# A change to a kernel

A Trainium2 kernel in raw Bass. Each change is traced through the code before it is run; then its result is given, and at the end why.

## The inputs

From the reference program:

~~~python
kernel_name = 'mk_xattn_ffn_d4_seqx_r8_6cdb69'
~~~

The reference program's inputs, by name, type and shape:

~~~text
x: float32 [64, 64, 128]
ctx_2048: float32 [64, 64, 256]
mask_BxS2_fk1: float32 [64, 64]
mask_BxS2_if0: int32 [64, 64]
L0_xattn_W_src: float32 [256, 256]
L0_xattn_b_src: float32 [256]
L0_xattn_W_tgt: float32 [128, 128]
L0_xattn_b_tgt: float32 [128]
L0_xattn_W_out: float32 [128, 256]
L0_xattn_b_out: float32 [128]
L0_ffn_w_router: float32 [128, 8]
L0_ffn_b_router: float32 [8]
L0_ffn_w1: float32 [8, 128, 512]
L0_ffn_b1: float32 [8, 512]
L0_ffn_w2: float32 [8, 512, 128]
L0_ffn_b2: float32 [8, 128]
L1_xattn_Wq: float32 [128, 1024]
L1_xattn_Wkv: float32 [256, 2048]
L1_xattn_null_kv: float32 [2, 64]
L1_xattn_Wout: float32 [1024, 128]
L1_xattn_ln_scale: float32 [128]
L1_xattn_ln_bias: float32 [128]
L1_ffn_Wg: float32 [128, 8]
L1_ffn_W1: float32 [8, 128, 176]
L1_ffn_W2: float32 [8, 128, 176]
L1_ffn_W3: float32 [8, 176, 128]
L1_ffn_Ws1: float32 [128, 352]
L1_ffn_Ws2: float32 [128, 352]
L1_ffn_Ws3: float32 [352, 128]
L2_xattn_W_in: float32 [128, 128]
L2_xattn_b_in: float32 [128]
L2_xattn_g_res: float32 [128]
L2_xattn_g_init: float32 [256]
L2_ffn_router_w: float32 [8, 128]
L2_ffn_router_b: float32 [8]
L2_ffn_gate_w: float32 [8, 128, 256]
L2_ffn_up_w: float32 [8, 128, 256]
L2_ffn_down_w: float32 [8, 256, 128]
L3_xattn_w_qkv: float32 [384, 128]
L3_xattn_w_proj: float32 [128, 128]
L3_xattn_b_proj: float32 [128]
L3_ffn_Wr: float32 [128, 8]
L3_ffn_br: float32 [8]
L3_ffn_W1: float32 [8, 128, 256]
L3_ffn_b1: float32 [8, 256]
L3_ffn_W2: float32 [8, 256, 128]
L3_ffn_b2: float32 [8, 128]
~~~

## The kernel

This version passes the check below. Parts that the changes do not touch are left out, as marked.

~~~python
from contextlib import ExitStack
import concourse.bass as bass
import numpy as np
from concourse import mybir
F32 = mybir.dt.float32
BF16 = mybir.dt.bfloat16
I32 = mybir.dt.int32
ALU = mybir.AluOpType
ACT = mybir.ActivationFunctionType
AX = mybir.AxisListType.X
P = 128
B, S, D, CTX = 64, 64, 128, 256
TILES = B * S // P
GT = 4
GROUPS = TILES // GT
# ... lines 16 to 22 stand in the diff
                 for engine in by_engine for name in by_engine[engine]}
        self.done = named
        self.semaphores = {engine: [named[name] for name in by_engine[engine]] for engine in by_engine}
        self.values = {name: HEADROOM for name in named}
    def at(self):
        return dict(self.values)
    def phase_ends(self, counts, default):
        for name in self.values:
            self.values[name] += counts.get(name, default)
class Link:
    def __init__(self, eng, semaphore, value):
        self.eng, self.semaphore, self.value = eng, semaphore, value
    def __call__(self, instruction):
        self.value = self.value + 1
        instruction.then_inc(self.semaphore, 1)
        self.eng.wait_ge(self.semaphore, self.value)
class Core:
    def __init__(self, nc, ctx):
        self.nc, self.ctx = nc, ctx
        self.x = self.sb("x_tok", [P, TILES, D])
        self.mean_var = self.sb("mean_var", [P, TILES, 2])
        self.rstd = self.sb("rstd", [P, TILES])
        self.ident = self.sb("ident", [P, P])
        self.ctx_loads = 0
    def sb(self, name, shape, dt=F32):
        return self.ctx.enter_context(self.nc.sbuf_tensor(name, shape, dt))
# ... lines 49 to 72 left out
    return isinstance(g, int) and g in which
def experts_phase(core, cfg, io, loaded, out=None):
    nc = core.nc
    n, per = cfg.chunks, cfg.per
    done, at = core.expert_signals.done, core.expert_signals.at()
    with ExitStack() as local:
        def sb(name, shape, dt=F32):
            return local.enter_context(nc.sbuf_tensor(f"{cfg.tag}_{name}", shape, dt))
        def pb(name, shape):
            return local.enter_context(nc.psum_tensor(f"{cfg.tag}_{name}", shape, F32))
        xn = sb("xn", [P, 2, GT, D])
        xt = sb("xt", [P, 2, GN])
# ... lines 85 to 102 left out
        stats = sb("stats", [P, GT, 6])
        mv = sb("mv", [P, GT, 2])
# ... lines 105 to 107 left out
        y_ps = pb("y_ps", [P, GN])
# ... lines 109 to 111 left out
        def _(pe):
            def turn_x(g, buf):
                pe.wait_ge(done["normed"], at["normed"] + g + 1)
                pe.wait_ge(done["x_updated"], at["x_updated"] + g - 2)
                for t in range(GT):
                    mm = nc.tensor.transpose(side[:, t * P:(t + 1) * P], xn[:, buf, t, :], core.ident[:, :])
                mm.then_inc(done["x_turned"], 1)
            def logits(g, buf):
                pe.wait_ge(done["xt_ready"], at["xt_ready"] + g + 1)
# ... lines 121 to 138 left out
            def project(g, buf, c):
                k = g * n + c
                pe.wait_ge(done["activated"], at["activated"] + k - 1)
                nc.tensor.matmul(g_ps[:, c % 2, :], io["w_in"][:, c * P:(c + 1) * P], xt[:, buf, :],
                                 start=True, stop=True).then_inc(done["projected"], 1)
# ... lines 144 to 189 left out
        def _(act_eng):
            def xt_out(g, buf):
                act_eng.wait_ge(done["x_turned"], at["x_turned"] + g + 1)
                nc.scalar.activation(xt[:, buf, :], side[:, :], ACT.Copy).then_inc(done["xt_ready"], 1)
# ... lines 194 to 234 left out
        def _(dve):
# ... lines 236 to 238 left out
            def norm(g, buf):
# ... lines 240 to 320 left out
            def weight(g, c):
# ... lines 322 to 324 left out
                if cfg.gated:
                    dve.wait_ge(done["up_projected"], at["up_projected"] + k + 1)
                    dve.wait_ge(done["weighted"], at["weighted"] + k)
                    V.tensor_tensor(prod[:, :], got, u_ps[:, c % 2, :], ALU.mult).then_inc(done["gated"], 1)
# ... lines 329 to 349 left out
            V.tensor_scalar(std[:, :], core.mean_var[:, :, 1], LN_EPS, None, ALU.add).then_inc(done["std_in"], 1)
# ... lines 351 to 355 left out
            V.reciprocal(core.rstd[:, :], std[:, :]).then_inc(done["rstd"], 1)
            dve.wait_ge(done["rstd"], at["rstd"] + 1)
# ... lines 358 to 375 left out
    counts = {"projected": GROUPS * n, "activated": GROUPS * n, "weighted": GROUPS * n, "summed": GROUPS * n,
              "spread": GROUPS * cfg.spreads, "route_step": GROUPS * cfg.route_steps,
              "update_step": GROUPS * UPDATE_STEPS, "std_in": 1, "std": 1, "rstd": 1, "cleared": 1,
# ... lines 379 to 381 left out
EXPERT_SIGNALS = {
    "PE": ("x_turned", "logits", "w_turned", "y_turned", "projected", "up_projected", "spread", "summed"),
    "ACT": ("xt_ready", "fn_ready", "y_out", "activated", "std"),
    "DVE": ("normed", "routed", "parts_ready", "x_updated", "gated", "weighted", "std_in", "rstd",
# ... lines 386 to 388 left out
HD0 = D // H0
PAIRS0 = H0 // 2
MASKED = -1e30
def over_tiles(eng, body):
    body(0, 0, 0)
    body(1, 1, 0)
    with eng.Fori(1, TILES // 2 - 1) as pair:
        body(pair * 2, 0, pair)
        body(pair * 2 + 1, 1, pair)
    body(TILES - 2, 0, TILES // 2 - 1)
    body(TILES - 1, 1, TILES // 2 - 1)
# ... lines 400 to 405 stand in the diff
    done, at = core.attention_signals.done, core.attention_signals.at()
    ctx_dram = core.dram["ctx_t"]
    k0 = core.ctx_loads
    def body(j, buf, pair):
        sp.wait_ge(done["v_projected"], at["v_projected"] + j - 1)
        src = ctx_dram[:, bass.ds(j, 1), :, :].rearrange("p j h t -> p (j h) t")
        if copies == 1:
            sp.dma_start(bufs[:, buf, :, :], src).then_inc(core.ctx_in[buf], 16)
            return
        src = src.rearrange("p h (b s) -> p (h b) s", b=2)
        for i in range(copies):
            sp.dma_start(bufs[:, buf, :, i, :], src).then_inc(core.ctx_in[buf], 16)
    over_tiles(sp, body)
    core.ctx_loads = k0 + copies * TILES // 2
def new_rstd(core, std, act_eng=None, dve=None):
    nc, done, at = core.nc, core.attention_signals.done, core.attention_signals.at()
# ... lines 422 to 424 left out
    if dve is not None:
        nc.vector.tensor_scalar(std[:, :], core.mean_var[:, :, 1], LN_EPS, None, ALU.add)\
            .then_inc(done["std_in"], 1)
        dve.wait_ge(done["std"], at["std"] + 1)
        nc.vector.reciprocal(core.rstd[:, :], std[:, :]).then_inc(done["rstd"], 1)
        dve.wait_ge(done["rstd"], at["rstd"] + 1)
def add_to_x(core, dve, link, j, result, stats, mv):
    V = core.nc.vector
    xj = core.x[:, bass.ds(j, 1), :]
# ... lines 434 to 438 left out
    V.tensor_copy(core.mean_var[:, bass.ds(j, 1), :], mv[:, :].unsqueeze(1))\
        .then_inc(core.attention_signals.done["updated"], 1)
ADD_STEPS = 3
# ... lines 442 to 450 left out
def l0_attention(core, io, loaded, out=None):
    nc = core.nc
    done, at = core.attention_signals.done, core.attention_signals.at()
    scale = float(HD0) ** -0.5
    with ExitStack() as local:
        def sb(name, shape, dt=F32):
            return local.enter_context(nc.sbuf_tensor("l0a_" + name, shape, dt))
        def pb(name, shape):
            return local.enter_context(nc.psum_tensor("l0a_" + name, shape, F32))
        ctx_sb = sb("ctx", [P, 2, 4, 2, S])
        mask_q = sb("mask_q", [P, B * S])
        mask_k = sb("mask_k", [P, TILES, S])
        xn = sb("xn", [P, 2, D])
        xt = sb("xt", [P, 2, P])
# ... lines 465 to 468 left out
        probs = sb("probs", [P, H0, S])
        top = sb("top", [P, H0])
        pt = sb("pt", [P, PAIRS0, P])
        o_sb = sb("o_sb", [P, H0, HD0])
        inv = sb("inv", [P, H0])
        ot = sb("ot", [P, P])
        ones = sb("ones", [1, P])
        std = sb("std", [P, TILES])
        stats = sb("stats", [P, 6])
        mv = sb("mv", [P, 2])
# ... lines 479 to 483 left out
        o_ps = pb("o_ps", [P, 512])
        ot_ps = pb("ot_ps", [P, 512])
        y_ps = pb("y_ps", [P, 512])
        o_view = o_ps[:, 0:H0 * (HD0 + 1)].rearrange("p (h d) -> p h d", d=HD0 + 1)
        ctx_base = core.ctx_loads
# ... lines 489 to 491 left out
        def _(sp):
            sp.dma_start(mask_q[:, :], core.dram["mask"].rearrange("b s -> (b s)").unsqueeze(0)
                         .broadcast_to([P, B * S])).then_inc(masks_in, 16)
            for b in range(2):
                keys = core.dram["mask"].rearrange("(j b) s -> b j s", b=2)[b:b + 1, :, :]
# ... lines 497 to 500 left out
        def _(pe):
            mmul = nc.tensor.matmul
            def turn_x(j, buf):
                pe.wait_ge(done["normed"], at["normed"] + j + 1)
                pe.wait_ge(done["xt_ready"], at["xt_ready"] + j)
                nc.tensor.transpose(x_ps[:, 0:P], xn[:, buf, :], core.ident[:, :]).then_inc(done["x_turned"], 1)
            def project(j, buf, pair):
                pe.wait_ge(done["xt_ready"], at["xt_ready"] + j + 1)
                pe.wait_ge(done["proj_read"], at["proj_read"] + j)
                pe.wait_ge(core.ctx_in[buf], (pair * 2 + ctx_base + 2) * 16)
# ... lines 511 to 514 left out
                mm.then_inc(done["projected"], 1)
                pe.wait_ge(done["v_ready"], at["v_ready"] + j)
# ... lines 517 to 522 left out
            def scores(j):
                pe.wait_ge(done["proj_read"], at["proj_read"] + j + 1)
                pe.wait_ge(done["s_read"], at["s_read"] + j)
                for b in range(2):
                    mm = mmul(s_ps[b * S:(b + 1) * S, :, :], qt[:, b * S:(b + 1) * S], k_diag[:, b, :, :],
                              start=True, stop=True)
                mm.then_inc(done["scored"], 1)
            def turn_p(j):
                pe.wait_ge(done["exped"], at["exped"] + j + 1)
                pe.wait_ge(done["pt_ready"], at["pt_ready"] + j)
                for c in range(PAIRS0):
                    mm = nc.tensor.transpose(pt_ps[:, c, :], probs[:, 2 * c:2 * c + 2, :], core.ident[:, :])
                mm.then_inc(done["p_turned"], 1)
            def weigh_v(j, buf):
                pe.wait_ge(done["pt_ready"], at["pt_ready"] + j + 1)
                pe.wait_ge(done["v_ready"], at["v_ready"] + j + 1)
                pe.wait_ge(done["o_ready"], at["o_ready"] + j)
# ... lines 540 to 543 left out
                mm.then_inc(done["pv_done"], 1)
            def turn_o(j):
                pe.wait_ge(done["o_ready"], at["o_ready"] + j + 1)
                pe.wait_ge(done["ot_ready"], at["ot_ready"] + j)
                nc.tensor.transpose(ot_ps[:, 0:P], o_sb[:, :, :], core.ident[:, :]).then_inc(done["o_turned"], 1)
            def final(j, buf):
                pe.wait_ge(done["ot_ready"], at["ot_ready"] + j + 1)
                pe.wait_ge(done["updated"], at["updated"] + j)
                mmul(y_ps[:, 0:D], xt[:, buf, :], io["w_o"][:, 0, :], start=True, stop=False)
                mmul(y_ps[:, 0:D], ot[:, :], io["w_o"][:, 1, :], start=False, stop=False)
                mmul(y_ps[:, 0:D], ones[:, :], io["b_o"], start=False, stop=True).then_inc(done["final"], 1)
# ... lines 555 to 575 left out
        def _(act_eng):
            A = nc.scalar
            def xt_out(j, buf):
                act_eng.wait_ge(done["x_turned"], at["x_turned"] + j + 1)
                act_eng.wait_ge(done["final"], at["final"] + j - 1)
                A.activation(xt[:, buf, :], x_ps[:, 0:P], ACT.Copy).then_inc(done["xt_ready"], 1)
            def v_out(j, buf):
                act_eng.wait_ge(done["v_projected"], at["v_projected"] + j + 1)
                act_eng.wait_ge(done["pv_done"], at["pv_done"] + j - 1)
                for b in range(2):
                    for h in range(2):
                        rows = slice(h * S, (h + 1) * S)
                        src = v_ps[rows, b * P:(b + 1) * P].rearrange("p (c h d) -> p c h d", h=2, d=HD0)
                        ins = A.activation(v_diag[rows, buf, b, :, h, 0:HD0], src[:, :, h, :], ACT.Copy)
                ins.then_inc(done["v_ready"], 1)
            def pt_out(j):
                act_eng.wait_ge(done["p_turned"], at["p_turned"] + j + 1)
                act_eng.wait_ge(done["pv_done"], at["pv_done"] + j)
                A.activation(pt[:, :, :], pt_ps[:, :, :], ACT.Copy).then_inc(done["pt_ready"], 1)
            def ot_out(j):
                act_eng.wait_ge(done["o_turned"], at["o_turned"] + j + 1)
                act_eng.wait_ge(done["final"], at["final"] + j)
                A.activation(ot[:, :], ot_ps[:, 0:P], ACT.Identity, bias=io["b_v"]).then_inc(done["ot_ready"], 1)
            def exps(j):
                act_eng.wait_ge(done["shifted"], at["shifted"] + j + 1)
                act_eng.wait_ge(done["p_turned"], at["p_turned"] + j)
                A.activation(probs[:, :, :], s_sb[:, :, :], ACT.Exp, scale=scale).then_inc(done["exped"], 1)
# ... lines 603 to 620 left out
        def _(dve):
            V = nc.vector
            def norm(j, buf):
                dve.wait_ge(done["x_turned"], at["x_turned"] + j - 1)
                V.tensor_scalar(xn[:, buf, :], core.x[:, bass.ds(j, 1), :], core.mean_var[:, bass.ds(j, 1), 0],
                                core.rstd[:, bass.ds(j, 1)], ALU.subtract, ALU.mult).then_inc(done["normed"], 1)
            def qk_out(j):
# ... lines 628 to 632 left out
                for b in range(2):
                    keys = qk_ps[:, P + b * S:P + (b + 1) * S].unsqueeze(1).broadcast_to([P, H0, S])
                    ins = V.scalar_tensor_tensor(k_diag[:, b, :, :], keys, io["b_k"], head, ALU.add, ALU.mult)
                ins.then_inc(done["proj_read"], 1)
            def soften(j):
# ... lines 638 to 646 left out
            def scale_o(j):
# ... lines 648 to 654 left out
            def update(j):
                dve.wait_ge(done["final"], at["final"] + j + 1)
                add_to_x(core, dve, Link(dve, done["add_step"], at["add_step"] + j * ADD_STEPS), j, y_ps[:, 0:D], stats, mv)
# ... lines 658 to 702 left out
HALF = PAIRS1 // 2
# ... lines 704 to 706 left out
def l1_attention(core, io, loaded, out=None):
    nc = core.nc
    done, at = core.attention_signals.done, core.attention_signals.at()
    scale = float(HD1) ** -0.5
    with ExitStack() as local:
        def sb(name, shape, dt=F32):
            return local.enter_context(nc.sbuf_tensor("l1a_" + name, shape, dt))
        ctx_sb = sb("ctx", [P, 2, 2, P])
        xn = sb("xn", [P, 2, D])
        xt = sb("xt", [P, P])
# ... lines 717 to 721 left out
        probs = sb("probs", [P, H1, S])
        top = sb("top", [P, H1])
        null = sb("null", [P, H1])
        pt = sb("pt", [P, PAIRS1, P])
        den = sb("den", [P, H1])
        inv = sb("inv", [P, H1])
        o_sb = sb("o_sb", [P, H1, HD1])
        ot = sb("ot", [P, PAIRS1, P])
        ones = sb("ones", [1, P])
        row = sb("row", [1, D])
        std = sb("std", [P, TILES])
        stats = sb("stats", [P, 6])
        mv = sb("mv", [P, 2])
# ... lines 735 to 741 left out
        act_ps = local.enter_context(nc.psum_tensor("l1a_act_ps", [P, 2, 512], F32))
        dve_ps = local.enter_context(nc.psum_tensor("l1a_dve_ps", [P, 4, 512], F32))
        s_ps = local.enter_context(nc.psum_tensor("l1a_s_ps", [P, 2, 512], F32))
        ctx_base = core.ctx_loads
        v_in = core.v_in
        def number(j, piece):
            if is_tile(j, -1):
                return piece
            return 3 + 7 * j + piece - (3 if is_tile(j, TILES - 1) else 0)
# ... lines 751 to 758 left out
            def body(j, buf, pair):
                sp.wait_ge(done["v_projected"], at["v_projected"] + j - 1)
                sp.sem_inc(core.passed, 1)
                sp.dma_start(ctx_sb[:, buf, :, :], core.dram["ctx_t"][:, bass.ds(j, 1), :, :]
                             .rearrange("p j h t -> p (j h) t")).then_inc(core.ctx_in[buf], 16)
                if is_tile(j, 0):
                    return
                spread(j - 1, 1 - buf)
# ... lines 767 to 780 left out
            def act_bank(j, piece):
                k = number(j, piece)
                pe.wait_ge(done["act_read"], at["act_read"] + (k if piece == XT else k - 1))
                return act_ps[:, piece % 2, :]
            def turn_x(j, buf):
                pe.wait_ge(done["normed"], at["normed"] + j + 2)
                to = act_bank(j, XT)
                nc.tensor.transpose(to[:, 0:P], xn[:, buf, :], core.ident[:, :]).then_inc(done["act_piece"], 1)
# ... lines 789 to 891 left out
            def out_to(j, piece, to, func=ACT.Copy):
                act_eng.wait_ge(done["act_piece"], at["act_piece"] + number(j, piece) + 1)
                src = act_ps[:, piece % 2, 0:P if piece == XT else 512]
                A.activation(to, src, func).then_inc(done["act_read"], 1)
            def exps(j):
                for p in range(2):
                    act_eng.wait_ge(done["shifted"], at["shifted"] + 2 * (j + 1) + p + 1)
                    hs = slice(p * H1 // 2, (p + 1) * H1 // 2)
                    A.activation(probs[:, hs, :], s_sb[:, hs, :], ACT.Exp, scale=scale).then_inc(done["exped"], 1)
                A.activation(null[:, :], top[:, :], ACT.Exp, scale=-scale).then_inc(done["null_ready"], 1)
# ... lines 902 to 925 left out
            def body(j, buf, pair):
                pool.wait_ge(done["y_stats"], at["y_stats"] + j + 1)
                pool.wait_ge(done["updated"], at["updated"] + j)
                G.tensor_tensor(y_var[:, :], y_mv[:, 1:2], eps[:, :], ALU.add).then_inc(done["pool_var"], 1)
                pool.wait_ge(done["pool_var"], at["pool_var"] + j + 1)
                G.tensor_tensor(y_rstd[:, :], y_var[:, :], minus_half[:, :], ALU.pow).then_inc(done["y_rstd"], 1)
            over_tiles(pool, body)
        @block.vector
        def _(dve):
            V = nc.vector
            def norm(j, buf):
                dve.wait_ge(done["projected"], at["projected"] + 2 * (j - 1))
                V.tensor_scalar(xn[:, buf, :], core.x[:, bass.ds(j, 1), :], core.mean_var[:, bass.ds(j, 1), 0],
                                core.rstd[:, bass.ds(j, 1)], ALU.subtract, ALU.mult).then_inc(done["normed"], 1)
# ... lines 940 to 994 left out
            def update(j):
# ... lines 996 to 1051 left out
def l2_depool(core, io, loaded, out=None):
    nc = core.nc
    done, at = core.depool_signals.done, core.depool_signals.at()
    with ExitStack() as local:
        def sb(name, shape, dt=F32):
            return local.enter_context(nc.sbuf_tensor("l2d_" + name, shape, dt))
        def pb(name, shape):
            return local.enter_context(nc.psum_tensor("l2d_" + name, shape, F32))
# ... lines 1060 to 1062 left out
        last = sb("last", [B, S])
# ... lines 1064 to 1071 left out
        xn = sb("xn", [P, 2, GT, D])
        xt = sb("xt", [P, GN])
        ctx_sb = sb("ctx", [P, 2, GT, CTX])
# ... lines 1075 to 1081 left out
        stats = sb("stats", [P, GT, 6])
        mv = sb("mv", [P, GT, 2])
        m_ps = pb("m_ps", [P, 2, 512])
        x_ps = pb("x_ps", [P, GN])
        y_ps = pb("y_ps", [P, 2, GN])
# ... lines 1087 to 1090 left out
        def _(sp):
            sp.dma_start(lens[:, :], core.dram["lens"]).then_inc(core.lens_in, 16)
            start_later_loads(core, sp, 4)
            tokens = core.dram["ctx_tok"].rearrange("(t p) f -> p t f", p=P)
            def body(g, buf):
                sp.wait_ge(done["patches"], at["patches"] + g - 1)
                sp.sem_inc(core.passed, 1)
                sp.dma_start(ctx_sb[:, buf, :, :], tokens[:, bass.ds(g * GT, GT), :]).then_inc(core.ctx_in[buf], 16)
            in_pairs(sp, body)
        @block.tensor
        def _(pe):
            mmul = nc.tensor.matmul
            def turn_x(g, buf):
                pe.wait_ge(done["normed"], at["normed"] + g + 1)
                pe.wait_ge(done["xt_ready"], at["xt_ready"] + g)
                for t in range(GT):
                    mm = nc.tensor.transpose(x_ps[:, t * P:(t + 1) * P], xn[:, buf, t, :], core.ident[:, :])
                mm.then_inc(done["x_turned"], 1)
            def mix(g, buf):
# ... lines 1110 to 1112 left out
                for t in range(GT):
                    to = y_ps[:, buf, t * P:(t + 1) * P]
# ... lines 1115 to 1124 left out
            def body(g, buf):
                if not is_group(g, GROUPS - 1):
                    turn_x(g + 1, 1 - buf)
                mix(g, buf)
                if not is_group(g, 0):
                    turn_y(g - 1)
# ... lines 1131 to 1148 left out
        def _(act_eng):
            A = nc.scalar
# ... lines 1151 to 1154 left out
            def group(g, buf, pair):
                y_out(g, buf)
                if not is_group(g, GROUPS - 1):
                    act_eng.wait_ge(done["x_turned"], at["x_turned"] + g + 2)
                    A.activation(xt[:, :], x_ps[:, :], ACT.Copy).then_inc(done["xt_ready"], 1)
                if not is_group(g, GROUPS - 2, GROUPS - 1):
                    squares_of(g + 2, buf, pair + 1)
            def squares_of(g, buf, pair):
                act_eng.wait_ge(core.ctx_in[buf], (pair + base + 1) * 16)
# ... lines 1164 to 1169 left out
            A.activation(std[:, :], std[:, :], ACT.Sqrt).then_inc(done["std"], 1)
            act_eng.wait_ge(done["std_in"], at["std_in"] + 2)
            A.activation(ms[:, :], ms[:, :], ACT.Sqrt).then_inc(done["std"], 1)
# ... lines 1173 to 1176 left out
            act_eng.wait_ge(done["x_turned"], at["x_turned"] + 1)
            A.activation(xt[:, :], x_ps[:, :], ACT.Copy).then_inc(done["xt_ready"], 1)
# ... lines 1179 to 1186 left out
        def _(pool):
            G = nc.gpsimd
            G.memset(minus_half[:, :], -0.5).then_inc(done["pool_setup"], 1)
            pool.wait_ge(done["pool_setup"], at["pool_setup"] + 1)
            def body(g, buf):
                pool.wait_ge(done["msq"], at["msq"] + g + 1)
                pool.wait_ge(done["patches"], at["patches"] + g)
                G.tensor_tensor(scale_c[:, :], msq[:, :], minus_half[:, :], ALU.pow).then_inc(done["scale_c"], 1)
            in_pairs(pool, body)
        @block.vector
        def _(dve):
            V = nc.vector
            def norm(g, buf):
                dve.wait_ge(done["x_turned"], at["x_turned"] + g - 1)
# ... lines 1201 to 1205 left out
                ins.then_inc(done["normed"], 1)
# ... lines 1207 to 1218 left out
            def update(g):
# ... lines 1220 to 1231 left out
                V.tensor_copy(core.mean_var[:, bass.ds(g * GT, GT), :], mv[:, :, :]).then_inc(done["updated"], 1)
# ... lines 1233 to 1274 left out
            for n in range(8):
                dve.wait_ge(done["spread"], at["spread"] + n + 1)
                V.tensor_scalar(flat[:, n * 512:(n + 1) * 512], m_ps[0:S, n % 2, :], io["number"], None, ALU.is_equal)\
# ... lines 1278 to 1288 left out
            update(GROUPS - 1)
    core.ctx_loads += GROUPS // 2
    if out is not None:
        store_x(core, out)
DEPOOL_SIGNALS = {
    "PE": ("x_turned", "mixed", "y_turned", "spread", "m_made"),
    "ACT": ("xt_ready", "y_out", "square_step", "std"),
    "Pool": ("pool_setup", "scale_c"),
    "DVE": ("normed", "patches", "msq", "updated", "update_step", "std_in", "setup_step", "plugged", "compared",
            "m_out"),
}
H3 = 16
HD3 = D // H3
KEYS3 = 2 * S
BANK_HEADS = 512 // KEYS3
BANKS3 = H3 // BANK_HEADS
def l3_attention(core, io, loaded, out=None):
# ... lines 1306 to 1322 stand in the diff
        s_sb = sb("s_sb", [P, H3, KEYS3])
        probs = sb("probs", [P, H3, KEYS3])
        top = sb("top", [P, H3])
        pt = sb("pt", [P, H3, P])
        inv = sb("inv", [P, H3])
        o_sb = sb("o_sb", [P, H3, HD3])
        ot = sb("ot", [P, P])
        ones = sb("ones", [1, P])
        std = sb("std", [P, TILES])
        stats = sb("stats", [P, 6])
        mv = sb("mv", [P, 2])
        act_ps = pb("act_ps", [P, 2, 512])
        s_ps = pb("s_ps", [P, BANKS3, BANK_HEADS, KEYS3])
# ... lines 1336 to 1542 stand in the diff
L1_FFN = Experts("l1f", 14, 1, ACT.Silu, top=2, gated=True)
L1_FFN.shared = True
L2_FFN = Experts("l2f", 16, 2, ACT.Silu, top=2, gated=True, br=True)
L3_FFN = Experts("l3f", 16, 2, ACT.Relu, top=1, b1=True, b2=True, br=True, times_prob=True)
WEIGHT_SLOTS = {1: "a", 5: "a", 3: "b", 7: "b"}
LOADED_IN = {5: 2, 7: 4}
SLOT_WORDS = {"a": 2 * L0_FFN.chunks * P, "b": 3 * L1_FFN.chunks * P}
PART_ROWS = (0, 32, 64)
SHARED_ROW = 96
def opening(core, src, loads):
    nc = core.nc
    kinds = (core.expert_signals, core.attention_signals, core.depool_signals)
    with ExitStack() as local:
        stats = local.enter_context(nc.sbuf_tensor("open_stats", [P, GT, 6], F32))
        mv = local.enter_context(nc.sbuf_tensor("open_mv", [P, GT, 2], F32))
        block = local.enter_context(nc.Block())
        @block.sync
        def _(sp):
            for g in range(GROUPS):
                sp.dma_start(core.x[:, g * GT:(g + 1) * GT, :],
                             src[g * GN:(g + 1) * GN, :].rearrange("(t p) d -> p t d", p=P))\
# ... lines 1564 to 1567 left out
        def _(pe):
            for kind in kinds:
                for semaphore in kind.semaphores.get("PE", ()):
                    pe.sem_inc(semaphore, HEADROOM)
        @block.scalar
        def _(act_eng):
            for kind in kinds:
                for semaphore in kind.semaphores.get("ACT", ()):
                    act_eng.sem_inc(semaphore, HEADROOM)
        @block.gpsimd
        def _(pool):
            for kind in kinds:
                for semaphore in kind.semaphores.get("Pool", ()):
                    pool.sem_inc(semaphore, HEADROOM)
        @block.vector
        def _(dve):
            V = nc.vector
            for kind in kinds:
                for semaphore in kind.semaphores.get("DVE", ()):
                    dve.sem_inc(semaphore, HEADROOM)
            link = Link(dve, core.statistics_step, 0)
            for g in range(GROUPS):
                dve.wait_ge(core.x_in[g], 16)
                for t in range(GT):
                    ins = V.bn_stats(stats[:, t, :], core.x[:, g * GT + t, :])
                link(ins)
                for t in range(GT):
                    ins = V.bn_aggr(mv[:, t, :], stats[:, t, :])
                link(ins)
                link(V.tensor_copy(core.mean_var[:, g * GT:(g + 1) * GT, :], mv[:, :, :]))
def program(nc, dram, out, phases="01234567"):
    with ExitStack() as ctx:
        core = Core(nc, ctx)
        core.expert_signals = Signals(nc, ctx, "experts", EXPERT_SIGNALS)
        core.attention_signals = Signals(nc, ctx, "attention", ATTENTION_SIGNALS)
        core.depool_signals = Signals(nc, ctx, "depool", DEPOOL_SIGNALS)
# ... lines 1604 to 1609 stand in the diff
        core.x_in = [ctx.enter_context(nc.semaphore(f"x_in_{g}")) for g in range(GROUPS)]
        core.passed = ctx.enter_context(nc.semaphore("passed"))
        core.out_done = ctx.enter_context(nc.semaphore("out_done"))
        loads, io = [], {}
        slots = {name: core.sb(f"weight_slot_{name}", [P, size]) for name, size in SLOT_WORDS.items()}
        later = {after: [] for after in LOADED_IN.values()}
        core.later = later
        def load(phase, *names):
            taken = [0]
            if str(phase) not in phases:
                return
            sem = ctx.enter_context(nc.semaphore(f"loaded_{phase}"))
            for name in names:
                a = dram[name]
                part = name.split("_", 1)[1]
                if phase in WEIGHT_SLOTS and part in ("w_in", "w_up", "w_out"):
# ... lines 1626 to 1628 left out
                    if part == "w_out":
# ... lines 1630 to 1636 left out
        sem0 = ctx.enter_context(nc.semaphore("loaded_consts"))
# ... lines 1638 to 1663 left out
        last = phases[-1]
        for p in sorted(int(c) for c in phases):
            got, held = ready[p]
            to = out if str(p) == last else None
# ... lines 1668 to 1671 left out
def laid_out(inputs):
# ... lines 1673 to 1680 left out
    ctx = a["ctx_2048"].reshape(TILES, P, 2, P)
# ... lines 1682 to 1717 left out
    step = np.arange(S)[:, None] - np.arange(S)[None, :]
# ... lines 1719 to 1770 left out
def kernel(**inputs):
# ... lines 1772 to 1777 left out
    dram = {n: nc.dram_tensor("in_" + n, a.shape, _mybir.dt.from_np(a.dtype), kind="ExternalInput").ap()
# ... lines 1779 to 1783 left out
~~~

## The check

Each version is built for the chip and then run in the instruction-level simulator with its race detector on. The run must end, and the outputs must be finite and agree with the reference within bounds. A version can fail by a data race, a semaphore race, a deadlock, NaN or inf, wrong values, a read of memory that it has not written, or a refusal by the build. The simulator fills memory that was never written with NaN and refuses most reads of bytes that still belong to an earlier tile. The race detector takes semaphore waits and drains, with what follows from them, as order. Queue order serves between TensorE's matmuls and transposes, except in the row-tile case below; on another engine it does not order a compute instruction's write after an earlier compute instruction's read, whatever the distance. It also counts as data races, when nothing orders them, two engines on one PSUM bank and 32-partition quadrant, reads included; two matmuls from different row tiles of one tiling mode into one bank and quadrant; and two Pool instructions in which different Q7 cores both read or both write the same 16 partitions, the cores being counted from each operand's start partition. A wait on an engine's compute instruction covers its earlier compute instructions. Most reads of SBUF or PSUM bytes last written under another tensor's name are refused, padding included.

## Change 1, to the kernel above

~~~diff
--- before.py
+++ after.py
@@ -16,7 +16,8 @@
 GN = GT * P
 NE = 8
 LN_EPS = 1e-5
-HEADROOM = 8
+SLOTS = 4
+HEADROOM = 16
 class Signals:
     def __init__(self, nc, ctx, kind, by_engine):
         named = {name: ctx.enter_context(nc.semaphore(f"{kind}_{name}"))
@@ -400,6 +401,16 @@
 def start_later_loads(core, sp, phase):
     for dst, dram, sem in core.later[phase]:
         sp.dma_start(dst, dram).then_inc(sem, 16)
+def over_slots(eng, step):
+    for slot in range(SLOTS):
+        step(slot, slot, 0)
+    with eng.Fori(1, TILES // SLOTS - 1) as quad:
+        for slot in range(SLOTS):
+            step(quad * SLOTS + slot, slot, quad)
+    for slot in range(SLOTS):
+        step(TILES - SLOTS + slot, slot, TILES // SLOTS - 1)
+def up_to_last(j):
+    return min(j, TILES - 1) if isinstance(j, int) else j
 def is_tile(j, *which):
     return isinstance(j, int) and j in which
 def load_contexts(core, sp, bufs, copies=1):
@@ -1306,17 +1317,15 @@
     nc = core.nc
     done, at = core.attention_signals.done, core.attention_signals.at()
     scale = float(HD3) ** -0.5
-    X, P0, O = 0, 1, 1 + BANKS3
-    PIECES = 2 + BANKS3
     with ExitStack() as local:
         def sb(name, shape, dt=F32):
             return local.enter_context(nc.sbuf_tensor("l3a_" + name, shape, dt))
         def pb(name, shape):
             return local.enter_context(nc.psum_tensor("l3a_" + name, shape, F32))
-        k_all = sb("k_all", [P, 2, 2, 2, S])
-        ctx_v = sb("ctx_v", [S, 2, 2, D])
-        v_all = sb("v_all", [P, 2, 2, H3, HD3 + 1])
-        xn = sb("xn", [P, 2, D])
+        k_all = sb("k_all", [P, SLOTS, 2, 2, S])
+        ctx_v = sb("ctx_v", [S, SLOTS, 2, D])
+        v_all = sb("v_all", [P, SLOTS, 2, H3, HD3 + 1])
+        xn = sb("xn", [P, SLOTS, D])
         xt = sb("xt", [P, P])
         qt = sb("qt", [P, P])
         q_head = sb("q_head", [P, 2, H3, S])
@@ -1336,207 +1345,233 @@
         qkv_ps = pb("qkv_ps", [P, 4, P])
         o_ps = pb("o_ps", [P, 512])
         o_view = o_ps[:, 0:H3 * (HD3 + 1)].rearrange("p (h d) -> p h d", d=HD3 + 1)
-        ctx_base = core.ctx_loads
-        def number(j, piece):
-            if is_tile(j, -1):
-                return 0
-            return 1 + PIECES * j + piece - (1 if is_tile(j, TILES - 1) else 0)
+        y_ps = o_ps[:, 256:256 + D]
+        loads_before = core.slot_loads
         def heads_of(p):
             return slice(p * BANK_HEADS, (p + 1) * BANK_HEADS)
+        def context_loads(quad):
+            return (2 * quad + loads_before + 2) * 16
         block = local.enter_context(nc.Block())
         @block.sync
         def _(sp):
             tokens = core.dram["ctx_tok"].rearrange("(j b s) f -> s j b f", b=2, s=S)
-            def body(j, buf, pair):
-                sp.wait_ge(done["pv_done"], at["pv_done"] + j - 1)
+            def step(j, slot, quad):
+                sp.wait_ge(done["pv_done"], at["pv_done"] + j - 3)
                 sp.sem_inc(core.passed, 1)
                 keys = core.dram["ctx_t"][:, bass.ds(j, 1), 0, :].rearrange("p j (b s) -> p (j b) s", b=2)
-                sp.dma_start(k_all[:, buf, :, 0, :], keys).then_inc(core.ctx_in[buf], 16)
-                sp.dma_start(ctx_v[:, buf, :, :], tokens[:, bass.ds(j, 1), :, D:2 * D]
-                             .rearrange("s j b f -> s (j b) f")).then_inc(core.ctx_in[buf], 16)
-            over_tiles(sp, body)
+                sp.dma_start(k_all[:, slot, :, 0, :], keys).then_inc(core.slot_in[slot], 16)
+                sp.dma_start(ctx_v[:, slot, :, :], tokens[:, bass.ds(j, 1), :, D:2 * D]
+                             .rearrange("s j b f -> s (j b) f")).then_inc(core.slot_in[slot], 16)
+            over_slots(sp, step)
         @block.tensor
         def _(pe):
             mmul = nc.tensor.matmul
-            def act_bank(j, piece):
-                k = number(j, piece)
-                same = piece == P0 and is_tile(j, TILES - 1)
-                pe.wait_ge(done["act_read"], at["act_read"] + (k if same else k - 1))
-                return act_ps[:, (piece + 1) % 2, :]
-            def turn_x(j, buf):
-                pe.wait_ge(done["normed"], at["normed"] + j + 2)
-                to = act_bank(j, X)
-                nc.tensor.transpose(to[:, 0:P], xn[:, buf, :], core.ident[:, :]).then_inc(done["act_piece"], 1)
-            def project(j):
-                pe.wait_ge(done["act_read"], at["act_read"] + number(j, X) + 1)
-                pe.wait_ge(done["k_ready"], at["k_ready"] + j + 1)
-                for i in range(2):
-                    mmul(qkv_ps[:, i, :], io["w_qkv"][:, i * D:(i + 1) * D], xt[:, :], start=True, stop=True)
+            def project(i):
+                pe.wait_ge(done["xt_ready"], at["xt_ready"] + i + 1)
+                pe.wait_ge(done["k_ready"], at["k_ready"] + i)
+                for part in range(2):
+                    mmul(qkv_ps[:, part, :], io["w_qkv"][:, part * D:(part + 1) * D], xt[:, :], start=True, stop=True)
                 for b in range(2):
                     mm = mmul(qkv_ps[S:P, 2 + b, :], xt[:, b * S:(b + 1) * S], io["w_qkv"][:, 2 * D:3 * D],
                               start=True, stop=True)
                 mm.then_inc(done["projected"], 1)
-            def scores(j, buf, pair):
-                pe.wait_ge(done["q_ready"], at["q_ready"] + j + 2)
-                pe.wait_ge(core.ctx_in[buf], (2 * pair + ctx_base + 2) * 16)
-                pe.wait_ge(done["shifted"], at["shifted"] + BANKS3 * (j + 1))
+            def turn_x(i, slot):
+                pe.wait_ge(done["normed"], at["normed"] + i + 1)
+                pe.wait_ge(done["xt_ready"], at["xt_ready"] + i)
+                if not is_tile(i, 0, 1, 2):
+                    pe.wait_ge(done["pt_ready"], at["pt_ready"] + BANKS3 * (i - 3))
+                nc.tensor.transpose(act_ps[:, 1, 0:P], xn[:, slot, :], core.ident[:, :])\
+                    .then_inc(done["x_turned"], 1)
+            def scores(i, slot, quad):
+                pe.wait_ge(done["q_ready"], at["q_ready"] + i + 1)
+                pe.wait_ge(core.slot_in[slot], context_loads(quad))
                 for p in range(BANKS3):
+                    pe.wait_ge(done["shifted"], at["shifted"] + BANKS3 * (i - 1) + p + 1)
                     for h in range(BANK_HEADS):
                         for b in range(2):
                             mm = mmul(s_ps[b * S:(b + 1) * S, p, h, :], q_head[:, b, p * BANK_HEADS + h, :],
-                                      k_all[:, buf, b, :, :], start=True, stop=True)
+                                      k_all[:, slot, b, :, :], start=True, stop=True)
                     mm.then_inc(done["scored"], 1)
             def turn_p(j):
                 for p in range(BANKS3):
                     pe.wait_ge(done["exped"], at["exped"] + BANKS3 * j + p + 1)
-                    to = act_bank(j, P0 + p)
+                    if p == 0:
+                        pe.wait_ge(done["ot_ready"], at["ot_ready"] + j - 1)
+                    elif p == 1:
+                        pe.wait_ge(done["xt_ready"], at["xt_ready"] + up_to_last(j + 3) + 1)
+                    else:
+                        pe.wait_ge(done["pt_ready"], at["pt_ready"] + BANKS3 * j + p - 1)
                     for h in range(BANK_HEADS):
-                        mm = nc.tensor.transpose(to[:, h * P:(h + 1) * P], probs[:, p * BANK_HEADS + h, :],
-                                                 core.ident[:, :])
-                    mm.then_inc(done["act_piece"], 1)
-            def weigh_v(j, buf):
+                        mm = nc.tensor.transpose(act_ps[:, p % 2, h * P:(h + 1) * P],
+                                                 probs[:, p * BANK_HEADS + h, :], core.ident[:, :])
+                    mm.then_inc(done["p_turned"], 1)
+            def turn_o(i):
+                pe.wait_ge(done["o_ready"], at["o_ready"] + i + 1)
+                pe.wait_ge(done["pt_ready"], at["pt_ready"] + BANKS3 * up_to_last(i + 1) + BANKS3 - 1)
+                pe.wait_ge(done["ot_ready"], at["ot_ready"] + i)
+                nc.tensor.transpose(act_ps[:, 0, 0:P], o_sb[:, :, :], core.ident[:, :]).then_inc(done["o_turned"], 1)
+            def weigh_v(j, slot):
                 pe.wait_ge(done["v_ready"], at["v_ready"] + j + 1)
-                pe.wait_ge(done["k_ready"], at["k_ready"] + j + 1)
-                pe.wait_ge(done["updated"], at["updated"] + j)
+                pe.wait_ge(done["o_ready"], at["o_ready"] + j)
                 for p in range(BANKS3):
-                    pe.wait_ge(done["act_read"], at["act_read"] + number(j, P0 + p) + 1)
+                    pe.wait_ge(done["pt_ready"], at["pt_ready"] + BANKS3 * j + p + 1)
                     for h in range(p * BANK_HEADS, (p + 1) * BANK_HEADS):
                         for b in range(2):
                             mm = mmul(o_ps[b * S:(b + 1) * S, h * (HD3 + 1):(h + 1) * (HD3 + 1)],
-                                      pt[:, h, b * S:(b + 1) * S], v_all[:, buf, b, h, :], start=True, stop=True)
+                                      pt[:, h, b * S:(b + 1) * S], v_all[:, slot, b, h, :], start=True, stop=True)
                 mm.then_inc(done["pv_done"], 1)
-            def turn_o(j):
-                pe.wait_ge(done["o_ready"], at["o_ready"] + j + 1)
-                to = act_bank(j, O)
-                nc.tensor.transpose(to[:, 0:P], o_sb[:, :, :], core.ident[:, :]).then_inc(done["act_piece"], 1)
-            def final(j):
-                pe.wait_ge(done["act_read"], at["act_read"] + number(j, O) + 1)
-                mmul(o_ps[:, 0:D], ot[:, :], io["w_proj"], start=True, stop=False)
-                mmul(o_ps[:, 0:D], ones[:, :], io["b_proj"], start=False, stop=True).then_inc(done["final"], 1)
-            def body(j, buf, pair):
-                last = is_tile(j, TILES - 1)
-                if not last:
-                    turn_x(j, 1 - buf)
+            def final(i):
+                pe.wait_ge(done["ot_ready"], at["ot_ready"] + i + 1)
+                pe.wait_ge(done["updated"], at["updated"] + i)
+                mmul(y_ps, ot[:, :], io["w_proj"], start=True, stop=False)
+                mmul(y_ps, ones[:, :], io["b_proj"], start=False, stop=True).then_inc(done["final"], 1)
+            def step(j, slot, quad):
+                if not is_tile(j, TILES - 2, TILES - 1):
+                    project(j + 2)
+                if not is_tile(j, TILES - 3, TILES - 2, TILES - 1):
+                    turn_x(j + 3, (slot + 3) % SLOTS)
+                if not is_tile(j, TILES - 1):
+                    scores(j + 1, (slot + 1) % SLOTS, quad + (slot + 1) // SLOTS)
+                turn_p(j)
+                if not is_tile(j, 0):
+                    turn_o(j - 1)
+                weigh_v(j, slot)
                 if not is_tile(j, 0):
                     final(j - 1)
-                if not last:
-                    project(j)
-                turn_p(j)
-                weigh_v(j, buf)
-                if not last:
-                    scores(j, 1 - buf, pair + buf)
-                turn_o(j)
             for s, v in loaded:
                 pe.wait_ge(s, v)
             pe.wait_ge(done["cleared"], at["cleared"] + 1)
-            turn_x(-1, 0)
-            project(-1)
-            scores(-1, 0, 0)
-            over_tiles(pe, body)
+            turn_x(0, 0)
+            project(0)
+            turn_x(1, 1)
+            project(1)
+            turn_x(2, 2)
+            scores(0, 0, 0)
+            over_slots(pe, step)
+            turn_o(TILES - 1)
             final(TILES - 1)
         @block.scalar
         def _(act_eng):
             A = nc.scalar
-            def out_to(j, piece, to):
-                act_eng.wait_ge(done["act_piece"], at["act_piece"] + number(j, piece) + 1)
-                src = act_ps[:, (piece + 1) % 2, 0:P if piece in (X, O) else 512]
-                A.activation(to, src, ACT.Copy).then_inc(done["act_read"], 1)
-            def exps(j):
+            def xt_out(i):
+                act_eng.wait_ge(done["x_turned"], at["x_turned"] + i + 1)
+                act_eng.wait_ge(done["projected"], at["projected"] + i)
+                A.activation(xt[:, :], act_ps[:, 1, 0:P], ACT.Copy).then_inc(done["xt_ready"], 1)
+            def pt_out(j):
+                act_eng.wait_ge(done["pv_done"], at["pv_done"] + j)
                 for p in range(BANKS3):
-                    act_eng.wait_ge(done["shifted"], at["shifted"] + BANKS3 * (j + 1) + p + 1)
+                    act_eng.wait_ge(done["p_turned"], at["p_turned"] + BANKS3 * j + p + 1)
+                    A.activation(pt[:, heads_of(p), :], act_ps[:, p % 2, :], ACT.Copy).then_inc(done["pt_ready"], 1)
+            def ot_out(i):
+                act_eng.wait_ge(done["o_turned"], at["o_turned"] + i + 1)
+                act_eng.wait_ge(done["final"], at["final"] + i)
+                A.activation(ot[:, :], act_ps[:, 0, 0:P], ACT.Copy).then_inc(done["ot_ready"], 1)
+            def exps(i):
+                for p in range(BANKS3):
+                    act_eng.wait_ge(done["shifted"], at["shifted"] + BANKS3 * i + p + 1)
+                    act_eng.wait_ge(done["p_turned"], at["p_turned"] + BANKS3 * (i - 1) + p + 1)
                     A.activation(probs[:, heads_of(p), :], s_sb[:, heads_of(p), :], ACT.Exp, scale=scale)\
                         .then_inc(done["exped"], 1)
-            def body(j, buf, pair):
-                last = is_tile(j, TILES - 1)
-                if not last:
-                    out_to(j, X, xt[:, :])
-                for p in range(BANKS3):
-                    out_to(j, P0 + p, pt[:, heads_of(p), :])
-                out_to(j, O, ot[:, :])
-                if not last:
-                    exps(j)
+            def step(j, slot, quad):
+                if not is_tile(j, TILES - 3, TILES - 2, TILES - 1):
+                    xt_out(j + 3)
+                pt_out(j)
+                if not is_tile(j, 0):
+                    ot_out(j - 1)
+                if not is_tile(j, TILES - 1):
+                    exps(j + 1)
             new_rstd(core, std, act_eng=act_eng)
-            out_to(-1, X, xt[:, :])
-            exps(-1)
-            over_tiles(act_eng, body)
+            for i in range(3):
+                xt_out(i)
+            exps(0)
+            over_slots(act_eng, step)
+            ot_out(TILES - 1)
         @block.gpsimd
         def _(pool):
             G = nc.gpsimd
-            def body(j, buf, pair):
-                pool.wait_ge(core.ctx_in[buf], (2 * pair + ctx_base + 2) * 16)
+            def q_and_v(i, slot, quad):
+                pool.wait_ge(done["pv_done"], at["pv_done"] + i - 3)
+                pool.wait_ge(core.slot_in[slot], context_loads(quad))
                 pool.sem_inc(core.passed, 1)
-                G.tensor_copy(v_all[0:S, buf, :, :, 0:HD3],
-                              ctx_v[:, buf, :, :].rearrange("p b (h d) -> p b h d", d=HD3)).then_inc(done["v_ready"], 1)
-                pool.wait_ge(done["k_ready"], at["k_ready"] + j + 1)
-                pool.wait_ge(done["scored"], at["scored"] + BANKS3 * j)
+                G.tensor_copy(v_all[0:S, slot, :, :, 0:HD3],
+                              ctx_v[:, slot, :, :].rearrange("p b (h d) -> p b h d", d=HD3))\
+                    .then_inc(done["v_ready"], 1)
+                pool.wait_ge(done["k_ready"], at["k_ready"] + i + 1)
+                pool.wait_ge(done["scored"], at["scored"] + BANKS3 * i)
                 for b in range(2):
                     ins = G.tensor_tensor(q_head[:, b, :, :],
                                           qt[:, b * S:(b + 1) * S].unsqueeze(1).broadcast_to([P, H3, S]),
                                           io["heads"].unsqueeze(2).broadcast_to([P, H3, S]), ALU.mult)
                 ins.then_inc(done["q_ready"], 1)
+            def step(j, slot, quad):
+                if not is_tile(j, TILES - 2, TILES - 1):
+                    q_and_v(j + 2, (slot + 2) % SLOTS, quad + (slot + 2) // SLOTS)
             for s, v in loaded:
                 pool.wait_ge(s, v)
             pool.wait_ge(done["cleared"], at["cleared"] + 2)
-            over_tiles(pool, body)
+            q_and_v(0, 0, 0)
+            q_and_v(1, 1, 0)
+            over_slots(pool, step)
         @block.vector
         def _(dve):
             V = nc.vector
-            def norm(j, buf):
-                dve.wait_ge(done["projected"], at["projected"] + j - 1)
-                V.tensor_scalar(xn[:, buf, :], core.x[:, bass.ds(j, 1), :], core.mean_var[:, bass.ds(j, 1), 0],
-                                core.rstd[:, bass.ds(j, 1)], ALU.subtract, ALU.mult).then_inc(done["normed"], 1)
-            def qkv_out(j, buf):
-                dve.wait_ge(done["projected"], at["projected"] + j + 1)
-                dve.wait_ge(done["q_ready"], at["q_ready"] + j)
-                dve.wait_ge(done["pv_done"], at["pv_done"] + j - 1)
+            def norm(i, slot):
+                dve.wait_ge(done["x_turned"], at["x_turned"] + i - 3)
+                V.tensor_scalar(xn[:, slot, :], core.x[:, bass.ds(i, 1), :], core.mean_var[:, bass.ds(i, 1), 0],
+                                core.rstd[:, bass.ds(i, 1)], ALU.subtract, ALU.mult).then_inc(done["normed"], 1)
+            def qkv_out(i, slot):
+                dve.wait_ge(done["projected"], at["projected"] + i + 1)
+                dve.wait_ge(done["q_ready"], at["q_ready"] + i)
+                dve.wait_ge(done["pv_done"], at["pv_done"] + i - 3)
                 V.tensor_copy(qt[:, :], qkv_ps[:, 0, :])
-                V.tensor_copy(k_all[:, buf, :, 1, :], qkv_ps[:, 1, :].rearrange("p (b s) -> p b s", b=2))
-                V.tensor_copy(v_all[S:P, buf, :, :, 0:HD3],
+                V.tensor_copy(k_all[:, slot, :, 1, :], qkv_ps[:, 1, :].rearrange("p (b s) -> p b s", b=2))
+                V.tensor_copy(v_all[S:P, slot, :, :, 0:HD3],
                               qkv_ps[S:P, 2:4, :].rearrange("p b (h d) -> p b h d", d=HD3))\
                     .then_inc(done["k_ready"], 1)
-            def soften(j):
-                link = Link(dve, done["soft_step"], at["soft_step"] + BANKS3 * j)
-                dve.wait_ge(done["exped"], at["exped"] + BANKS3 * j)
+            def soften(i):
+                link = Link(dve, done["soft_step"], at["soft_step"] + BANKS3 * i)
                 for p in range(BANKS3):
-                    dve.wait_ge(done["scored"], at["scored"] + BANKS3 * j + p + 1)
+                    dve.wait_ge(done["scored"], at["scored"] + BANKS3 * i + p + 1)
+                    dve.wait_ge(done["exped"], at["exped"] + BANKS3 * (i - 1) + p + 1)
                     link(V.tensor_reduce(top[:, heads_of(p)], s_ps[:, p, :, :], AX, ALU.max))
                     V.tensor_tensor(s_sb[:, heads_of(p), :], s_ps[:, p, :, :],
                                     top[:, heads_of(p)].unsqueeze(2).broadcast_to([P, BANK_HEADS, KEYS3]),
                                     ALU.subtract).then_inc(done["shifted"], 1)
             def scale_o(j):
                 dve.wait_ge(done["pv_done"], at["pv_done"] + j + 1)
+                dve.wait_ge(done["o_turned"], at["o_turned"] + j)
                 link = Link(dve, done["o_step"], at["o_step"] + j)
                 link(V.reciprocal(inv[:, :], o_view[:, :, HD3]))
                 V.tensor_tensor(o_sb[:, :, :], o_view[:, :, 0:HD3],
                                 inv[:, :].unsqueeze(2).broadcast_to([P, H3, HD3]), ALU.mult)\
                     .then_inc(done["o_ready"], 1)
-            def update(j):
-                dve.wait_ge(done["final"], at["final"] + j + 1)
-                add_to_x(core, dve, Link(dve, done["add_step"], at["add_step"] + j * ADD_STEPS), j, o_ps[:, 0:D], stats, mv)
-            def body(j, buf, pair):
-                last = is_tile(j, TILES - 1)
+            def update(i):
+                dve.wait_ge(done["final"], at["final"] + i + 1)
+                add_to_x(core, dve, Link(dve, done["add_step"], at["add_step"] + i * ADD_STEPS), i, y_ps, stats, mv)
+            def step(j, slot, quad):
+                if not is_tile(j, TILES - 2, TILES - 1):
+                    qkv_out(j + 2, (slot + 2) % SLOTS)
+                if not is_tile(j, TILES - 1):
+                    soften(j + 1)
+                if not is_tile(j, TILES - 4, TILES - 3, TILES - 2, TILES - 1):
+                    norm(j + 4, slot)
+                scale_o(j)
                 if not is_tile(j, 0):
                     update(j - 1)
-                if not last:
-                    qkv_out(j + 1, 1 - buf)
-                scale_o(j)
-                if not last:
-                    soften(j + 1)
-                if not is_tile(j, TILES - 2, TILES - 1):
-                    norm(j + 2, buf)
             V.memset(ones[:, :], 1.0).then_inc(done["cleared"], 1)
             V.memset(v_all[:, :, :, :, :], 1.0).then_inc(done["cleared"], 1)
             dve.wait_ge(done["cleared"], at["cleared"] + 2)
             new_rstd(core, std, dve=dve)
             for s, v in loaded:
                 dve.wait_ge(s, v)
-            norm(0, 0)
-            norm(1, 1)
+            for i in range(SLOTS):
+                norm(i, i)
             qkv_out(0, 0)
+            qkv_out(1, 1)
             soften(0)
-            over_tiles(dve, body)
+            over_slots(dve, step)
             update(TILES - 1)
-    core.ctx_loads += TILES
+    core.slot_loads += 2 * TILES // SLOTS
     if out is not None:
         store_x(core, out)
 L0_FFN = Experts("l0f", 32, 4, ACT.Gelu, top=1, b1=True, b2=True, br=True)
@@ -1604,6 +1639,8 @@
         core.statistics_step = ctx.enter_context(nc.semaphore("statistics_step"))
         core.dram = dram
         core.ctx_in = [ctx.enter_context(nc.semaphore(f"ctx_in_{b}")) for b in range(2)]
+        core.slot_in = [ctx.enter_context(nc.semaphore(f"slot_in_{slot}")) for slot in range(SLOTS)]
+        core.slot_loads = 0
         core.v_in = [ctx.enter_context(nc.semaphore(f"v_in_{b}")) for b in range(2)]
         core.lens_in = ctx.enter_context(nc.semaphore("lens_in"))
         core.masks_in = ctx.enter_context(nc.semaphore("masks_in"))
~~~

### Trace

1. Hunks in order.
 - `HEADROOM` goes 8 to 16 and `SLOTS = 4` appears.
 - `over_slots` and `up_to_last` are added; `over_slots` gives four static trips, a `Fori` over quads 1..6, and four static trips (TILES = 32).
 - In `l3_attention`, `k_all`, `ctx_v`, `v_all` and `xn` go from 2 to 4 slots.
 - `y_ps = o_ps[:, 256:256 + D]` now names part of the `o_ps` bank.
 - SP loads per slot on `core.slot_in[slot]`.
 - PE, ACT, Pool and DVE programs are rewritten around `x_turned`, `xt_ready`, `p_turned`, `pt_ready`, `o_turned`, `ot_ready` in place of `act_piece`/`act_read`.
 - `program` creates four `slot_in` semaphores and `slot_loads = 0`.

2. PSUM layout. H3 = 16, KEYS3 = 128, BANK_HEADS = 4, BANKS3 = 4. `act_ps` takes 2 banks, `s_ps` 4, `qkv_ps` 1 and `o_ps` 1, so 8 in all. `o_view` covers columns 0..143 and `y_ps` columns 256..383 of the same bank. The bytes are disjoint, but bank and quadrants are shared.

3. Headroom. Among the lowest waits in `l3_attention` are `at["pv_done"] + j - 3` at j = 0, and `at["shifted"] + BANKS3 * (i - 1) + p + 1` at i = 0, p = 0, both base minus 3. Both stay positive. The opening adds `HEADROOM` from the same constant that `values` uses, so the two agree.

4. Context slots. At j = 4 SP waits for `pv_done` base + 1, so tile 0 has been weighed. That covers the keys (scores precede `weigh_v` on PE) and `ctx_v` (`weigh_v` waits for `v_ready`). The first load wait is (0 + 0 + 2) * 16 = 32, exactly both DMAs of slot 0; quad 1 asks for 64, and quad 7 asks for 256 = 8 * 32. The next pair on a slot starts only after its Pool and PE readers passed that wait, so a partial count cannot satisfy it. Slot carry: j = 3 calls `scores(4, 0, quad + 1)`, correct.

5. Can the start-up stall? `turn_x(0..2)` need `normed` 1..3, given by the four norms. `project(1)` needs `k_ready` 1 from `qkv_out(0)`. `qkv_out(1)` needs `q_ready` 1, from Pool's `q_and_v(0)`. In step 0, `project(2)` needs `xt_ready` 3 and `k_ready` 2; `turn_x(3)` needs `xt_ready` 3; `scores(1)` needs tile 0's `shifted`. `turn_p(0)` at p = 1 needs `xt_ready` 4, from `xt_out(3)`, whose `projected` 3 was just issued. `weigh_v(0)` needs `pt_ready` 1..4. Nothing waits backwards.

6. Step 1 and the end. `turn_o(0)` wants `pt_ready` 4*1+3 = 7, which `pt_out(1)` reaches before `ot_out(0)`. `final(0)` needs `ot_ready` 1 and `updated` 0. DVE's `update(0)` follows `scale_o(1)`, whose `pv_done` 2 is met by `weigh_v(1)`. At j = 31, `turn_p` asks for `xt_ready` min(34, 31)+1 = 32, the full count; `turn_o(31)` asks for 4*31+3 = 127 of 128. No hang appears.

7. `act_ps` banks. Bank 0 carries pieces 0, 2 and the O transpose. `turn_p(j)` at p = 0 waits for `ot_ready` j - 1, and `ot_out(j-2)` follows `pt_out(j-1)` on ACT, so the earlier bank-0 reads are covered. `turn_o(j-1)` waits for piece 2. Bank 1: `turn_x(i)` waits for `pt_ready` 4(i-3), all pieces of tile i-4, and p = 1 waits for the x read. Ordered.

8. `s_ps` and SBUF partners. `scores(i)` waits bank by bank for the previous `shifted`, and the max before it was linked. `soften(i)` waits for the previous `exped` before rewriting `s_sb`; `exps(i)` waits for the previous `p_turned` before rewriting `probs`. `qkv_ps` is guarded by `k_ready` i before `project(i)`. `xn` slot reuse waits for `x_turned` i - 3. These close.

9. Now the shared `o_ps` bank. Does anything keep PE's `final(j-1)` from DVE's `scale_o(j)`? PE ends `weigh_v(j)` with `pv_done`, then issues `final(j - 1)`. Take j = 1: `final(0)` waits for `ot_ready` 1 and `updated` 0. `ot_ready` 1 comes from `ot_out(0)`, after `turn_o(0)`, after `o_ready` 1, which is `scale_o(0)`. `updated` 0 is only headroom. Neither names `scale_o(1)`, which runs as soon as `pv_done` 2 arrives and reads `o_view` twice. `o_ready` 2 is not waited for by PE until `weigh_v(2)` or `turn_o(1)`, both later than `final(0)`.

10. Could another chain close it? The reverse order would need DVE's `scale_o(1)` to wait for `final` 1, but that wait is in `update(0)`, after `scale_o(1)`. Its `o_turned` 1 predates `final(0)`. So DVE's read of columns 0..143 and PE's write of columns 256..383 share all four quadrants of one bank without order. The Trainium skill's PSUM page says disjoint columns of one bank still collide between two engines, and the check counts it.

11. A middle trip, j = 10: `final(9)` waits for `ot_ready` 10 and `updated` 9; `scale_o(10)` waits for `pv_done` 11 and `o_turned` 10. The same pair is open on every trip from 1 on.

12. The other side: `update(j-1)` reads `y_ps` after `scale_o(j)`, while PE's `weigh_v(j+1)` waits for `o_ready` j + 1, `v_ready` and `pt_ready`. For j = 1, `weigh_v(2)` can write while `update(0)` reads. The `shifted` and `k_ready` values it inherits come from `soften(2)` and `qkv_out(3)`, before `update(0)` on DVE. `updated` 1 is asked for only by `final(1)`, later. A second open pair.

13. Rest. `start=True` in `final` clears the bank's bits and not its data, and every `weigh_v` matmul also starts afresh, so values do not suffer from the flags. The slot growth is 2048 + 2048 + 2304 + 1024 = 7424 bytes on each partition; the total cannot be formed from the printed lines. The `phase_ends` call for attention is left out, but no later attention phase uses it.

14. Weighing. Start-up, slots and `act_ps` hold. The fault is the `o_ps` bank shared between `y_ps` and `o_view`: `final(0)` against `scale_o(1)` is met first and is unordered on any schedule, then `weigh_v(2)` against `update(0)`. The forecast is a data race reported as a PSUM bank conflict.

Verdict before the run: it fails with a data race (chance of passing: 4 in 100).

### Result

The version failed with a data race.

~~~text
PsumBankConflict: PSUM bank conflict (core 0): DVE READ(l3a_o_ps) and the earlier PE WRITE(l3a_o_ps) both use PSUM bank 7, partitions 0-31, and nothing orders them: the earlier instruction is PE instruction #5815 and engine DVE is only synchronized with PE instructions through #5814.
Prior Instruction I-14095 :  PE Matmult wait:S[attention_updated]>=80 out=[dt.float32@l3a_o_ps_set+256:[[512, 128], [1, 128]]] in=[dt.float32@s_l3a_w_proj_set:[[128, 128], [1, 128]], dt.float32@l3a_ot_set:[[128, 128], [1, 128]]] start_tensor_calc=True stop_tensor_calc=False tile_size=(128, 128) tile_position=(0, 0) 
Current Instruction I-16123 : DVE Reciprocal wait:S[attention_o_turned]>=49 out=[dt.float32@l3a_inv_set:[[16, 128], [1, 16]]] in=[dt.float32@l3a_o_ps_set+8:[[512, 128], [9, 16]]]  update:S[attention_o_step]++1
~~~

## Trying a fix

Step 9: the PE matmul at `l3a_o_ps+256` is `final(0)`, PE #5815; the DVE reciprocal at `+8` is `scale_o(1)`, ordered only through #5814. Step 12's pair stands open too. `final` must await the next tile's `o_ready`, and `weigh_v` the `updated` of two tiles earlier.

~~~diff
--- before.py
+++ after.py
@@ -1414,4 +1414,5 @@
                 pe.wait_ge(done["v_ready"], at["v_ready"] + j + 1)
                 pe.wait_ge(done["o_ready"], at["o_ready"] + j)
+                pe.wait_ge(done["updated"], at["updated"] + j - 1)
                 for p in range(BANKS3):
                     pe.wait_ge(done["pt_ready"], at["pt_ready"] + BANKS3 * j + p + 1)
@@ -1424,4 +1425,5 @@
                 pe.wait_ge(done["ot_ready"], at["ot_ready"] + i + 1)
                 pe.wait_ge(done["updated"], at["updated"] + i)
+                pe.wait_ge(done["o_ready"], at["o_ready"] + up_to_last(i + 1) + 1)
                 mmul(y_ps, ot[:, :], io["w_proj"], start=True, stop=False)
                 mmul(y_ps, ones[:, :], io["b_proj"], start=False, stop=True).then_inc(done["final"], 1)
~~~

The bank now passes in order through `weigh_v(j)`, `scale_o(j)`, `final(j - 1)`, `update(j - 1)` and `weigh_v(j + 1)`. No cycle appears: `scale_o(j)` needs only PE work issued before `final(j - 1)`, and `update(j - 1)` precedes DVE's next step. At the end `up_to_last(32) + 1` is 32, the full `o_ready` count; at j = 0 the new wait is base minus 1, inside `HEADROOM`. A later hidden race or a wrong count in an unprinted line is the remaining risk. Chance of passing: 88 in 100.

The patched version passed the check.

The pass confirms that the two added waits order the `o_ps` bank and leave no hang; neither was tested alone, and the patched version was not run on a chip. It cures the fault. Given up is the overlap of `final(j - 1)` with `scale_o(j)` and of `weigh_v(j + 1)` with `update(j - 1)`. Another place to mend is the order on both engines: PE's `final(j - 1)` before `weigh_v(j)`, which waits for `updated` plus j as before the change, and DVE's `update(j - 1)` before `scale_o(j)`. With PE's order alone changed, `weigh_v(j)` would wait for `update(j - 1)`, which stands behind `scale_o(j)` on DVE, and that waits for `weigh_v(j)`: a deadlock. This was not run.

## Why change 1 failed

The rule comes from the message and from the Trainium skill's PSUM page: two engines on one bank and quadrant collide, even in disjoint columns. On a chip, DVE's reads could come back wrong if the accesses overlap in time (not run).

The kernel before the change also shared `o_ps`. There `final(j - 1)` preceded `weigh_v(j)`, which waited for `updated` plus j, so `scale_o(j)` came after both.

The trace in hindsight. The cause was reached as reported. Steps 9 and 10 decided it and hold: they listed the waits of `final(0)` and `scale_o(1)` and found none joining them.

Step 12's second pair, `weigh_v(2)` against `update(0)`, is real by the code but was not reported; the patched version orders it with the `updated` wait in `weigh_v`. Step 13 noted that the space total could not be formed; the simulator message shows that the build went through. The failing run stopped early in the phase, but the patched version ran to the end with the rest of the change in place.

To carry over. When a pipelining change moves one result into unused columns of another result's PSUM bank and reorders the stages, check for each pair of engines on that bank and 32-partition quadrant that waits order each access, reads included, against the other engine's, whatever the columns.
